# A change to a kernel

A Trainium2 kernel in raw Bass. Each change is traced through the code before it is run; then its result is given, and at the end why.

## The inputs

From the reference program:

~~~python
kernel_name = 'mk_audio_tower_d1_tok_audfeat512_r4_3da636'
_drawn_inputs = setup_inputs
def setup_inputs(seed: int=0):
    np.random.seed(seed)
    _w = jnp.asarray
    def _rec_inputs():
        import jax
        import jax.numpy as jnp
        _rk = jax.random.key(seed)
        x = -0.000392918 + 0.999932 * jax.random.normal(jax.random.fold_in(_rk, 1), (64, 125, 128), jnp.float32)
        return x
    x = _rec_inputs()
    def _L0_tok_setup():
        import jax, jax.numpy as jnp
        import numpy as np
        from jax import lax
        B, T, D = (32, 256, 128)
        UNITS, WINDOW = (128, 3)
        key = jax.random.key(seed)
        k1, k2 = jax.random.split(key)
        x = jax.random.normal(k1, (B, T, D), dtype=jnp.float32)
        kernel = jax.random.normal(k2, (WINDOW, D, UNITS * 3), dtype=jnp.float32) * 0.05
        return {'x': x, 'kernel': kernel}
    _L0_tok_all = _L0_tok_setup()
    _L0_tok_in = {k: v for k, v in _L0_tok_all.items() if k in ('kernel',)}
    del _L0_tok_all
    def _L0_attn_setup():
        import jax, jax.numpy as jnp
        import numpy as np
        BATCH, SEQ, CH, ORDER = (4, 2048, 128, 64)
        def _rtf_kernel(A, B, L):
            C = A.shape[0]
            a = jnp.concatenate([jnp.ones((C, 1), A.dtype), A], axis=-1)
            a_f = jnp.fft.rfft(a, n=L, axis=-1)
            b_f = jnp.fft.rfft(B, n=L, axis=-1)
            return jnp.fft.irfft(b_f / a_f, n=L, axis=-1)
        key = jax.random.key(seed)
        k1, k2, k3 = jax.random.split(key, 3)
        x = jax.random.normal(k1, (BATCH, SEQ, CH), dtype=jnp.float32)
        A = 0.01 * jax.random.normal(k2, (CH, ORDER), dtype=jnp.float32)
        B = 0.01 * jax.random.normal(k3, (CH, ORDER), dtype=jnp.float32)
        h0 = jnp.zeros((1,), dtype=jnp.float32)
        return {'x': x, 'A': A, 'B': B, 'h0': h0}
    _L0_attn_all = _L0_attn_setup()
    _L0_attn_in = {k: v for k, v in _L0_attn_all.items() if k in ('A', 'B', 'h0')}
    del _L0_attn_all
    def _L0_ffn_setup():
        import jax, jax.numpy as jnp
        import numpy as np
        TOP_K = 2
        key = jax.random.key(seed)
        k1, k2, k3, k4 = jax.random.split(key, 4)
        B, S, D, F, E = (4, 128, 128, 512, 16)
        hidden_states = jax.random.normal(k1, (B, S, D), dtype=jnp.float32)
        gate_weight = jax.random.normal(k2, (E, D), dtype=jnp.float32) * 0.02
        w1 = jax.random.normal(k3, (E, F, D), dtype=jnp.float32) * 0.02
        w2 = jax.random.normal(k4, (E, D, F), dtype=jnp.float32) * 0.02
        return {'hidden_states': hidden_states, 'gate_weight': gate_weight, 'w1': w1, 'w2': w2}
    _L0_ffn_all = _L0_ffn_setup()
    _L0_ffn_in = {k: v for k, v in _L0_ffn_all.items() if k in ('gate_weight', 'w1', 'w2')}
    del _L0_ffn_all
    return {'x': x, 'L0_tok_kernel': _L0_tok_in['kernel'], 'L0_attn_A': _L0_attn_in['A'], 'L0_attn_B': _L0_attn_in['B'], 'L0_attn_h0': _L0_attn_in['h0'], 'L0_ffn_gate_weight': _L0_ffn_in['gate_weight'], 'L0_ffn_w1': _L0_ffn_in['w1'], 'L0_ffn_w2': _L0_ffn_in['w2']}
def setup_inputs(seed=0):
    import zlib
    import numpy as np
    out = dict(_drawn_inputs(seed))
    spreads = {}
    factors = {'L0_attn_A': 5.213}
    for name, (base, spread) in spreads.items():
        noise = np.random.default_rng([zlib.crc32(name.encode()), seed]).standard_normal(out[name].shape)
        drawn = base * np.exp(spread * noise) if base else spread * noise
        out[name] = jnp.asarray(drawn.astype(out[name].dtype))
    for name, factor in factors.items():
        out[name] = (out[name] * factor).astype(out[name].dtype)
    return out
~~~

## The kernel

This version passes the check below. Parts that the changes do not touch are left out, as marked.

~~~python
from contextlib import ExitStack
import numpy as np
import concourse.bass as bass
from concourse import mybir
FP32 = mybir.dt.float32
FP32R = mybir.dt.float32r
BF16 = mybir.dt.bfloat16
I32 = mybir.dt.int32
ALU = mybir.AluOpType
ACT = mybir.ActivationFunctionType
AX = mybir.AxisListType
B, TIN, D = 64, 125, 128
WIN = 3
T = TIN - WIN + 1
ORDER = 64
NF = T // 2 + 1
E, FF = 16, 512
EPS = 1e-5
CB = 4
# ... lines 20 to 32 left out
HB = 8
NHB = B // HB
QB = 16
NQ = B // QB
# ... lines 37 to 39 left out
SLOT = 128
NTOK = B * T
NT = (2 * NTOK + E * (SLOT - 1)) // SLOT
UNROLL = 24
GG = 3
GSLOTS = 8
GBUF = GG * GSLOTS
QA = 2
REGS = 6
NA = -(-(2 * QA * QB * T - E * (SLOT - 1)) // SLOT) // REGS * REGS
NB = NT - NA
# ... lines 51 to 53 left out
OG = 4
ON_ACT = 16
PER_Q = ON_ACT // OG
BITS = 8
PASSES = (NT - REGS - UNROLLED) // UNROLL
assert NT % GG == 0 and UNROLL == GBUF and NT <= 256 and NA <= UNROLLED <= B
# ... lines 60 to 69 stand in the diff
BIAS_HI = 0x4B000000 >> 7
TROW = 128
NEG = -3.0e38
ARENA = 10128
# ... lines 74 to 100 left out
def build(nc, x, wconv, fa, fb, h0, gate, w1, w2, dft, idft, route, match, out, kpad, table):
# ... lines 102 to 106 left out
    def sem(name):
        return ctx.enter_context(nc.semaphore(name))
    with ctx:
# ... lines 110 to 125 left out
        def carve(*dims, dt=FP32):
            n = int(np.prod(dims))
            words = n if dt != BF16 else (n + 1) // 2
            part = arena[:, used[0]:used[0] + words]
            used[0] += words
            assert used[0] <= ARENA, used[0]
            if dt != FP32:
                part = part.bitcast(dt)[:, 0:n]
            if len(dims) == 2:
                part = part.rearrange("p (a b) -> p a b", a=dims[0])
            if len(dims) == 3:
                part = part.rearrange("p (a b c) -> p a b c", a=dims[0], b=dims[1])
# ... lines 138 to 149 left out
        GTs = x2T.rearrange("p k b t -> p (k b t)")[:, 0:2 * GG * SLOT].rearrange("p (k n) -> p k n", k=2)
# ... lines 151 to 161 left out
        bitsT = carve(T, dt=BF16)
# ... lines 163 to 167 left out
        at = used[0]
# ... lines 169 to 184 left out
        eidf = carve(NT // REGS)
# ... lines 186 to 192 left out
        at = E * FF
        OH = BIG[:, at:at + B * E].bitcast(BF16).rearrange("p (q k b e) -> p q k b e", q=NQ, k=2, b=QB)
# ... lines 195 to 208 left out
        ends = gl1[0:E - 1, 3 * B + NT:3 * B + 2 * NT]
# ... lines 210 to 235 left out
        matchb = sb("matchb", [128, OG * 128], BF16)
        identb = sb("identb", [128, 128], BF16)
        samef = sb("samef", [128, 128], BF16)
# ... lines 239 to 242 left out
        iotb = sb("iotb", [128, NT], BF16)
        bmask = sb("bmask", [128, HB])
        onef = sb("onef", [128, 128])
        oner = sb("oner", [128, 128], FP32R)
        P = [pb(f"P{n}") for n in range(8)]
        PG, PX, PH, PR, PW = P[0:3], P[3], (P[4], P[5]), P[5:7], P[7]
        PK = (P[4], P[7], P[7], P[7])
        PT = P[4]
        PRT = P[5]
        XP = (P[0], P[1], P[2], P[3], P[6], P[7])
# ... lines 253 to 263 stand in the diff
        x_in = [sem(f"x_in{n}") for n in range(XBUF)]
        w1_in = [sem(f"w1_in{n}") for n in range(2)]
        w2_in = sem("w2_in")
        kpad_out = sem("kpad_out")
# ... lines 268 to 299 left out
        count_ready = sem("count_ready")
        rank_mm = sem("rank_mm")
        base_mm = sem("base_mm")
        rank_read = sem("rank_read")
# ... lines 304 to 319 left out
        logits_mm = sem("logits_mm")
        route_step = sem("route_step")
# ... lines 322 to 327 left out
        ring_mm = sem("ring_mm")
        bits_mm = sem("bits_mm")
        bitsT_ready = sem("bitsT_ready")
        match_ok = sem("match_ok")
        esum_zero = sem("esum_zero")
        code_mm = sem("code_mm")
        idx_ready = sem("idx_ready")
        ends_ready = sem("ends_ready")
        eid_mm = sem("eid_mm")
# ... lines 337 to 342 stand in the diff
        hsum_mm = sem("hsum_mm")
        y_step = sem("y_step")
        R_ready = sem("R_ready")
        RT_mm = sem("RT_mm")
# ... lines 347 to 361 left out
        def expert_bank(n):
            return XP[n % len(XP)]
# ... lines 364 to 368 left out
        def store(queue, n):
            queue.wait_ge(mixed, n + 1)
            for lo, hi in ((0, SPLIT), (SPLIT, T)):
                queue.dma_start(ov[lo:hi, 4 * n:4 * n + 4], H[lo:hi, 4 * n:4 * n + 4]).then_inc(out_done, 16)
        block = ctx.enter_context(nc.Block())
        @block.sync
        def _(sp):
            def load_x(c):
                for lo, hi in ((0, SPLIT), (SPLIT, TIN)):
                    sp.dma_start(xin[lo:hi, c % XBUF], xr[c, lo:hi]).then_inc(x_in[c % XBUF], 16)
# ... lines 379 to 420 left out
            def write_table(g):
                sp.wait_ge(xn2_act, g + 1)
                sp.wait_ge(xn2_pool, g + 1)
                for lo, hi in ((0, SPLIT), (SPLIT, T)):
                    sp.dma_start(tv[lo:hi, g * QB:(g + 1) * QB],
                                 XN[lo:hi, g * QB:(g + 1) * QB]).then_inc(table_out[g // QA], 16)
            def clear(m, lo, hi):
                sp.wait_ge(ring_mm, W1_AT[m] + 1)
                sp.dma_start(esum[:, lo * FF:hi * FF],
                             bass.AP(table.tensor, 0, [[0, 128], [1, (hi - lo) * FF]])).then_inc(esum_zero, 16)
            for g in range(QA):
# ... lines 432 to 442 stand in the diff
                store(sp, n)
            sp.wait_ge(out_done, 4 * NHB * 16)
        @block.gpsimd
        def _(pool):
            pool.memset(onef[:], 1.0)
# ... lines 448 to 453 left out
            pool.affine_select(out=ident[:], in_=onef[:], compare_op=ALU.is_equal, fill=0.0, base=0,
# ... lines 455 to 474 left out
            nc.gpsimd.tensor_scalar(matchb[:], match_in[:], 1.0, None, ALU.mult).then_inc(match_ok, 1)
# ... lines 476 to 504 left out
            def gather(n, g):
# ... lines 506 to 508 left out
                ).then_inc(gathered[g if g < EARLY_GROUPS else (g - EARLY_GROUPS) % GSLOTS], 16)
            pool.wait_ge(idx_ready, 1)
            pool.wait_ge(table_out[0], 2 * QA * 16)
            pool.wait_ge(zero_out, 32)
            for g, (first, count) in enumerate(GROUPS):
                if g >= EARLY_GROUPS:
                    pool.wait_ge(group_mm, g - (GSLOTS if g >= EARLY_GROUPS + GSLOTS else EARLY_GROUPS) + 1)
                for n in range(first, first + count):
                    if n == QA * QB:
                        pool.wait_ge(table_out[1], 2 * (NQ - QA) * 16)
                    if n == NA:
                        pool.wait_ge(idx_ready, 2)
                    gather(n, g)
            pool.wait_ge(esum_step, NT)
# ... lines 523 to 529 left out
        def _(pe):
            def x_transposes(c, k, nth):
                pe.wait_ge(x_in[k], 32 * (nth + 1))
# ... lines 533 to 561 left out
            def w1_transposes(m):
                e = (m + E // 2) % E
                pe.wait_ge(w1_in[m // (E // 2)], 16)
                pe.wait_ge(ring_read, W1_AT[m] - 1)
                for q in range(4):
                    mm = nc.tensor.transpose(PR[W1_AT[m] % 2][:, q * 128:(q + 1) * 128], w1raw[:, e, q], ident[:])
                mm.then_inc(ring_mm, 1)
            def logits(n):
                pe.wait_ge(ring_read, n + 1)
                bank, at = P[n // 4], (n % 4) * 64
                for q in range(4):
                    mm = nc.tensor.matmul(bank[0:T, at + q * E:at + q * E + WARM], x2T[:, n % 2, q], gateT[:, 0:WARM],
                                          start=True, stop=True)
                mm.then_inc(logits_mm, 1)
            def x2_transposes(n):
                if n >= 2:
                    pe.wait_ge(ring_read, n - 1)
# ... lines 579 to 593 stand in the diff
                pe.wait_ge(mask_ready, q + 1)
                for h in range(2):
# ... lines 596 to 609 stand in the diff
                                     befb[:].unsqueeze(1).to_broadcast([128, 2, 128]), start=False, stop=False)
                nc.tensor.matmul(both[:, :, 128:256], spread(2 * q, T),
                                 samef[:].unsqueeze(1).to_broadcast([128, 2, 128]), start=False, stop=False)
                nc.tensor.matmul(bank[0:T, :], identb[0:T, 0:T], OH[0:T, q].rearrange("p k b e -> p (k b e)"),
                                 start=False, stop=True).then_inc(rank_mm, 1)
                base = P[q][:, 4:6]
                nc.tensor.matmul(base, oneb[0:1, :], biasb[0:1, :], start=True, stop=False)
                for c in range(2 * q):
                    nc.tensor.matmul(base, samef[:], spread(c, 2), start=False, stop=False)
                nc.tensor.matmul(P[q][:, 5:6], samef[:], cntP[:, 2 * q:2 * q + 1], start=False, stop=False)
                nc.tensor.matmul(base, befb[:], cntP[:, 2 * q:2 * q + 2], start=False, stop=True).then_inc(base_mm, 1)
# ... lines 621 to 632 left out
            def bit_transposes(q):
                pe.wait_ge(bits_ready, q + 1)
                if q >= 1:
                    pe.wait_ge(bitsT_ready, q)
                nc.tensor.transpose(PK[q][:, 0:T], bits_f[0:T], ident[0:T, 0:T]).then_inc(bits_mm, 1)
            def matches(q):
                pe.wait_ge(bitsT_ready, q + 1)
                for a in range(PER_Q):
# ... lines 641 to 652 stand in the diff
                    mm = nc.tensor.transpose(P[q][:, h * 128:(h + 1) * 128], Vs[:, h * 128:(h + 1) * 128], ident[:])
                mm.then_inc(VT_mm, 1)
            pe.wait_ge(pool_const, 1)
            keep_warm(PW, 4)
# ... lines 657 to 724 left out
            def totals(nth, chunks):
                for c in range(chunks):
                    mm = nc.tensor.matmul(total_at, samef[:], cntP[:, c:c + 1], start=(c == 0), stop=(c == chunks - 1))
                mm.then_inc(total_mm, 1)
            def tile_base(nth):
                pe.wait_ge(tiles_ready, nth)
                nc.tensor.matmul(base_at, befe[:], tilesb[:, nth - 1:nth], start=True, stop=True).then_inc(tile_base_mm, 1)
            def tile_experts(nth, n):
# ... lines 733 to 739 stand in the diff
                        pe.wait_ge(HB_ready, before + 2 * c + k + 1)
                        mm = nc.tensor.matmul(bank[:, 0:HBs.shape[-1]], part[:, c], HBs[:, k, c],
                                              start=(c == 0 and k == 0), stop=(c == chunks - 1 and k == 1))
                mm.then_inc(code_mm, 1)
            def g_transposes(g, landed, sources):
                pe.wait_ge(landed[0], landed[1])
                if not (isinstance(g, int) and g < 1):
                    pe.wait_ge(GT_ready, g)
                for j, src in enumerate(sources):
# ... lines 749 to 754 stand in the diff
                first, count = GROUPS[g]
                slot = g if g < EARLY_GROUPS else (g - EARLY_GROUPS) % GSLOTS
                users = [i for i in range(g + 1) if i == slot or (i >= EARLY_GROUPS and (i - EARLY_GROUPS) % GSLOTS == slot)]
                g_transposes(g, (gathered[slot], 16 * sum(GROUPS[i][1] for i in users)),
                             [row_of(n) for n in range(first, first + count)])
# ... lines 760 to 766 stand in the diff
                    pe.wait_ge(esum_step, n - 5)
                elif n == 4:
                    pe.wait_ge(ring_read, MATCH_AT[NQ - 1, PER_Q - 1] + 1)
                elif n == 5:
# ... lines 771 to 778 stand in the diff
                        pe.wait_ge(eid_ready, 2)
                    load_experts((n // REGS + 1) % 2, n // REGS + 1)
# ... lines 781 to 819 stand in the diff
            pe.wait_ge(VT_ready, 6)
            for c in range(NCHUNK):
                nc.tensor.matmul(count_at, spread(c, 128), samef[:, 0:E], start=(c == 0), stop=(c == NCHUNK - 1))
            totals(2, NCHUNK)
# ... lines 824 to 833 stand in the diff
                expert_of(n)
                if n in RT_AT:
                    pe.wait_ge(R_ready, 1)
                    h = RT_AT.index(n)
                    if h == 0:
                        pe.wait_ge(ring_read, MATCH_AT[NQ - 1, PER_Q - 1] + 1)
                    else:
                        pe.wait_ge(RT_low, h)
                    for k in range(4):
                        b = (4 * h + k) * HB
                        mm = nc.tensor.transpose(PRT[:, k * T:(k + 1) * T],
                                                 L[0:T, b:b + HB].rearrange("p b e -> p (b e)"), ident[0:T, 0:T])
                    mm.then_inc(RT_mm, 1)
            with pe.Fori(0, PASSES) as i:
                for j in range(GSLOTS):
                    n = i * UNROLL + (UNROLLED + j * GG)
                    g = i * GSLOTS + (EARLY_GROUPS + j)
                    slot = (j + 1) % GSLOTS
                    g_transposes(g + 1, (gathered[slot], (i + (j + 1) // GSLOTS) * (16 * GG) + 32 * GG),
                                 rows[slot * GG:(slot + 1) * GG])
                    if j * GG % REGS == 0:
                        load_experts((j * GG // REGS + 1) % 2, i * (UNROLL // REGS) + ((UNROLLED + j * GG) // REGS + 1))
# ... lines 856 to 862 stand in the diff
                    transposes_of(g + 1)
                expert_of(n)
            keep_warm(PT, 8)
            pe.wait_ge(esum_step, NT)
            for e in range(E):
                if e >= 4:
                    pe.wait_ge(y_step, e - 3)
                if e not in in_parts:
                    nc.tensor.matmul(P[e % 4][:, :], onef[:], esum[:, e * FF:(e + 1) * FF],
                                     start=True, stop=True).then_inc(hsum_mm, 1)
                else:
                    k = in_parts.index(e) % 2
                    pe.wait_ge(sum_low, in_parts.index(e) + 1)
                    nc.tensor.matmul(P[e % 4][:, :], oner[:], sumh[:, k], start=True, stop=False)
                    nc.tensor.matmul(P[e % 4][:, :], oner[:], suml[:, k], start=False, stop=True).then_inc(hsum_mm, 1)
# ... lines 878 to 897 left out
        def _(act):
# ... lines 899 to 907 left out
            def copy_xT(c, k, first):
# ... lines 909 to 911 left out
                nc.scalar.copy(xh[:, k], PX[:, 0:XW]).then_inc(xh_ready, 1)
# ... lines 913 to 917 left out
            def copy_w1T(m):
                e = (m + E // 2) % E
                act.wait_ge(ring_mm, W1_AT[m] + 1)
                if m == 0:
                    act.wait_ge(zero_out, 32)
                    act.wait_ge(match_ok, 1)
                nc.scalar.copy(w1T[:, e * FF:(e + 1) * FF], PR[W1_AT[m] % 2][:, :]).then_inc(ring_read, 1)
            def filters(q, k, nth):
                act.wait_ge(stage_in[k], 16 * (nth + 1))
# ... lines 927 to 930 left out
                nc.scalar.copy(dst, stage[:, k, :, ::-1]).then_inc(hank_ready, 1)
# ... lines 932 to 937 left out
            nc.scalar.copy(abT[:].rearrange("p a c -> p (a c)"), PW[0:ORDER, 0:256]).then_inc(filt_ev, 1)
# ... lines 939 to 966 left out
            nc.scalar.copy(gateT[:, 0:E], PW[:, 0:E]).then_inc(gateT_ready, 1)
# ... lines 968 to 982 left out
            def copy_x2T(n):
                act.wait_ge(ring_mm, n + 1)
                if n >= 2:
                    act.wait_ge(logits_mm, n - 1)
                nc.scalar.copy(x2T[:, n % 2].rearrange("p b t -> p (b t)"), PR[n % 2][:, 0:4 * T]).then_inc(ring_read, 1)
# ... lines 988 to 995 left out
            def copy_V(q):
# ... lines 997 to 999 left out
                nc.scalar.copy(Vs[:], P[q][:, QW:2 * QW]).then_inc(V_ready, 1)
            def copy_bits(q):
                act.wait_ge(bits_mm, q + 1)
                if q >= 1:
                    act.wait_ge(ring_mm, MATCH_AT[q - 1, PER_Q - 1] + 1)
                nc.scalar.copy(bitsT[:], PK[q][:, 0:T]).then_inc(bitsT_ready, 1)
            def low_onehots(q):
                if q >= 2:
                    act.wait_ge(pick_mm, q - 1)
                for a in range(PER_Q):
                    act.wait_ge(ring_mm, MATCH_AT[q, a] + 1)
# ... lines 1011 to 1022 left out
            for n in range(12, 16):
                if n == 14:
                    code_OH(0)
                for b in mine[per + 2 * (n - 12):per + 2 * (n - 11)]:
# ... lines 1027 to 1052 stand in the diff
                silu(expert_bank(n))
            def silus_past(g):
                copy_of(g + 1)
                for n in range(GROUPS[g - 1][0] + 1 if g else 0, GROUPS[g][0] + 1):
                    silu_of(n)
                    if n in RT_AT:
                        h = RT_AT.index(n)
                        act.wait_ge(RT_mm, h + 1)
# ... lines 1061 to 1080 stand in the diff
                for j in range(GSLOTS):
                    g = i * GSLOTS + (EARLY_GROUPS + j)
# ... lines 1083 to 1090 stand in the diff
                if i >= 2:
                    act.wait_ge(hsum_mm, in_parts[i - 2] + 1)
                nc.scalar.copy(sumh[:, i % 2], esum[:, e * FF:(e + 1) * FF]).then_inc(sum_high, 1)
            act.wait_ge(y_transposed, 1)
            for b in range(HB):
                nc.scalar.mul(yh[:, b], P[4][:, 0:128], bmask[:, b:b + 1]).then_inc(yh_ready, 1)
            for n in range(1, 2 * NHB, 2):
                store(act, n)
        @block.vector
        def _(dve):
            v = nc.vector
            def moments(st, m, ve, done, count, ready):
                v.tensor_tensor(m[:, 1], st[:, :, 1], st[:, :, 4], ALU.subtract)
                v.tensor_tensor(m[:, 2], st[:, :, 2], st[:, :, 5], ALU.add)
                v.tensor_tensor(m[:, 0], st[:, :, 1], st[:, :, 4], ALU.add).then_inc(done, 1)
                dve.wait_ge(done, count + 1)
                v.scalar_tensor_tensor(out=m[:, 1], in0=m[:, 1], scalar=0.25, in1=m[:, 1],
                                       op0=ALU.mult, op1=ALU.mult)
                v.tensor_scalar(m[:, 2], m[:, 2], 1.0 / D, EPS, ALU.mult, ALU.add).then_inc(done, 1)
                dve.wait_ge(done, count + 2)
                v.tensor_scalar(m[:, 0], m[:, 0], 0.5, None, ALU.mult).then_inc(done, 1)
                v.tensor_tensor(ve, m[:, 1], m[:, 2], ALU.add).then_inc(ready, 1)
            def cell(c, k):
                dve.wait_ge(gate_act, 3 * c + 3)
                v.scalar_tensor_tensor(out=cc[:, k], in0=fg[:, k], scalar=-1.0, in1=zg[:, k],
                                       op0=ALU.add, op1=ALU.mult).then_inc(cell_step, 1)
# ... lines 1117 to 1124 left out
            def H_of(c, q):
                at = c * CB + q
# ... lines 1127 to 1134 left out
            def norm(c, k):
                dve.wait_ge(rstd1, c + 1)
                for q in range(CB):
                    at = c * CB + q
# ... lines 1139 to 1190 left out
            v.tensor_scalar(kp[:, T - 1:T], PW[:, T - 1:T], h0c[:, 0:1], None, ALU.add).then_inc(filt_step, 1)
# ... lines 1192 to 1213 left out
            for g in range(NCG):
# ... lines 1215 to 1221 left out
                v.tensor_tensor(hv, hv, gl[0:T, g % 2], ALU.add).then_inc(H_added, 1)
# ... lines 1223 to 1227 left out
            def moments2(g):
# ... lines 1229 to 1233 left out
                v.tensor_tensor(m[:, 0], st[:, :, 1], st[:, :, 4], ALU.add).then_inc(bn2, 1)
# ... lines 1235 to 1237 left out
                v.tensor_scalar(m[:, 2], m[:, 2], 1.0 / D, EPS, ALU.mult, ALU.add).then_inc(bn2, 1)
                dve.wait_ge(bn2, 3 * g + 3)
                v.tensor_tensor(ve2[0:T, qb], m[:, 1], m[:, 2], ALU.add).then_inc(ve2_ready, 1)
            def shift(g):
                dve.wait_ge(rstd2, g + 1)
                qb = slice(g * QB, (g + 1) * QB)
                v.scalar_tensor_tensor(out=nmr[0:T, qb], in0=mm2[0:T, 0, qb], scalar=-1.0, in1=rs2[0:T, qb],
                                       op0=ALU.mult, op1=ALU.mult).then_inc(nmr_ready, 1)
            rs = [0]
            def step(ins):
                rs[0] += 1
                ins.then_inc(route_step, 1)
                dve.wait_ge(route_step, rs[0])
            def top2(q, between):
                def then(ins, i):
                    rs[0] += 1
                    ins.then_inc(route_step, 1)
                    between(i)
                    dve.wait_ge(route_step, rs[0])
                def each(part):
                    return part.unsqueeze(2).to_broadcast([T, QB, E])
                rk = rankb[0:T].unsqueeze(1).to_broadcast([T, QB, E])
                qb = slice(q * QB, (q + 1) * QB)
                given = P[q][0:T, 0:QW].rearrange("p (b e) -> p b e", b=QB)
                rest = LW[0:T, q % 2]
                dve.wait_ge(logits_mm, 4 * q + 4)
                for k, src in enumerate((given, rest)):
                    pick, best, first = OH[0:T, q, k], mx[0:T, k, qb], firstb[0:T, k]
                    then(v.tensor_reduce(best, src, AX.X, ALU.max), 6 * k)
                    then(v.tensor_tensor(pick, src, each(best), ALU.is_equal), 6 * k + 1)
                    then(v.tensor_tensor(pick, pick, rk, ALU.mult), 6 * k + 2)
                    then(v.tensor_reduce(first, pick, AX.X, ALU.max), 6 * k + 3)
                    a = v.tensor_tensor(pick, rk, each(first), ALU.is_equal)
                    then(a, 6 * k + 4)
                    if k == 0:
                        then(v.scalar_tensor_tensor(out=rest, in0=pick, scalar=NEG, in1=given, op0=ALU.mult,
                                                    op1=ALU.add), 5)
                both = mask[0:T, q].rearrange("p (b e) -> p b e", b=QB)
                v.tensor_tensor(both, OH[0:T, q, 0], OH[0:T, q, 1], ALU.add).then_inc(mask_ready, 1)
            def counts(q):
                dve.wait_ge(count_mm, q + 1)
                v.tensor_copy(cntP[:, 2 * q:2 * q + 2], P[q][:, 0:2]).then_inc(count_ready, 1)
            def places(q):
                dve.wait_ge(rank_mm, q + 1)
                rs[0] += 1
                v.tensor_reduce(picked[0:T].rearrange("p (b k) -> p k b", k=2),
                                PK[q][0:T, :].rearrange("p (k b e) -> p k b e", k=2, e=E), AX.X, ALU.max).then_inc(rank_read, 1)
# ... lines 1285 to 1289 left out
                dve.wait_ge(rank_read, q + 1)
# ... lines 1291 to 1318 left out
            def nothing(i):
# ... lines 1320 to 1327 left out
            def more_stats(g):
                def between(i):
                    lo = g * QB + (4 * i + 2) // 3
# ... lines 1331 to 1339 left out
            def tile_counts(nth):
                dve.wait_ge(total_mm, nth)
# ... lines 1342 to 1346 left out
                else:
                    step(v.tensor_copy(tiles_f[:, 1:2], tiles_i[:, 1:2]))
                    v.tensor_tensor(tilesb[:, 1:2], tiles_f[:, 1:2], taken[:], ALU.subtract).then_inc(tiles_ready, 1)
            def tile_ends(n):
                v.scalar_tensor_tensor(out=ends[:, 0:n], in0=iotb[0:E - 1, 0:n], scalar=tend[0:E - 1, 0:1],
                                       in1=pow16[0:E - 1, 0:n], op0=ALU.is_ge, op1=ALU.mult).then_inc(ends_ready, 1)
            def first_list():
                dve.wait_ge(tile_base_mm, 1)
                dve.wait_ge(tiles_ready, 1)
                v.tensor_copy(begin[:], base_at)
# ... lines 1357 to 1363 stand in the diff
                v.tensor_tensor(begin[:], base_at, taken[:], ALU.subtract)
                step(v.tensor_tensor(tend[:], base_at, tilesb[:, 1:2], ALU.add))
                tile_ends(NB)
            def places_in_list(chunks, outside):
                c = slice(0, chunks)
                step(v.tensor_scalar(RX[:, :, c], RhiX[:, :, c], taken[:, 0:1], OUT_OF_LIST, outside, ALU.mult))
                step(v.scalar_tensor_tensor(out=RX[:, :, c], in0=RhiX[:, :, c], scalar=begin[:, 0:1], in1=RX[:, :, c],
                                            op0=ALU.add, op1=ALU.add))
            def tile_onehots(HBs, c):
                n = HBs.shape[-1]
                for k in range(2):
                    v.tensor_scalar(HBs[:, k, c], iotb[:, 0:n], RX[:, k, c:c + 1], code_b[:, c:c + 1],
                                    ALU.is_equal, ALU.mult).then_inc(HB_ready, 1)
            def experts_of_tiles(nth, lo, n):
                dve.wait_ge(eid_mm, nth)
                word = slice(lo // REGS, (lo + n) // REGS)
                step(v.tensor_reduce(eidf[0:1, word], eid_at[:, 0:n].rearrange("p (n k) -> p n k", k=REGS), AX.X, ALU.add))
                v.tensor_copy(eid[0:1, word], eidf[0:1, word]).then_inc(eid_ready, 1)
            def index_list(nth, bank, lo, n):
                dve.wait_ge(code_mm, nth)
                at = idx[:, lo:lo + n]
                step(v.tensor_scalar(at, bank[:, 0:n].bitcast(I32), 16, None, ALU.arith_shift_right))
                v.tensor_scalar(at, at, float((127 - EXPO - 1) * TROW), own_row, ALU.subtract, ALU.max).then_inc(idx_ready, 1)
            words = [dve.alloc_register(f"dve_experts{k}") for k in range(2)]
            place = dve.alloc_register("dve_place")
            def load_experts(parity, block):
                dve.load(words[parity], eid[0:1, bass.ds(block, 1)])
            def accumulate(n, bank, k):
                word = dve.snap(words[k // REGS % 2], min_val=0, max_val=16 ** REGS - 1)
                dve.reg_mov(place, ((word >> (4 * (k % REGS))) & 15) * FF)
                first = dve.snap(place, min_val=0, max_val=(E - 1) * FF)
# ... lines 1395 to 1397 left out
                at = esum[:, bass.ds(first, FF)]
                v.tensor_tensor(at, at, bank[:, :], ALU.add).then_inc(esum_step, 1)
            def add_tile(n):
                if n == 0:
                    dve.wait_ge(esum_zero, 64)
                if n % REGS == 0 and n + REGS < NT:
                    if n + 2 * REGS > NA:
                        dve.wait_ge(eid_ready, 2)
# ... lines 1406 to 1410 left out
            counts(1)
# ... lines 1412 to 1417 left out
            shift(2)
            places(1)
            places_in_list(2 * QA, ALU.is_ge)
            low_onehots(1, 0)
# ... lines 1422 to 1437 stand in the diff
                if i in (7, 9):
                    low_onehots(2, (i - 7) // 2)
            top2(3, between)
            counts(3)
# ... lines 1442 to 1446 left out
            step(v.tensor_scalar(small[:, 0], count_at, 1.0, None, ALU.max))
# ... lines 1448 to 1463 left out
            dve.wait_ge(pick_mm, NQ)
# ... lines 1465 to 1469 left out
            v.tensor_tensor(L[0:T], L[0:T], Ltmp[0:T], ALU.add).then_inc(R_ready, 1)
# ... lines 1471 to 1485 left out
            for e in range(E):
# ... lines 1487 to 1489 left out
                v.tensor_tensor_reduce(out=junk[e % 2], in0=w2_sb[:, e], in1=P[e % 4][:, :], scale=1.0, scalar=0.0,
                                       op0=ALU.mult, op1=ALU.add, accum_out=y[:, e:e + 1]).then_inc(y_step, 1)
            dve.wait_ge(y_step, E)
            v.tensor_tensor(yrep[:], y.unsqueeze(1).to_broadcast([128, HB, E]),
                            small[:, 1].unsqueeze(1).to_broadcast([128, HB, E]), ALU.mult).then_inc(y_step, 1)
# ... lines 1495 to 1501 left out
            for n in range(2 * NHB):
                dve.wait_ge(mix_mm, n + 1)
                hv = H[0:T, 4 * n:4 * (n + 1)].rearrange("p b c -> p (b c)")
                v.tensor_tensor(hv, P[n % 4][0:T, :], hv, ALU.add).then_inc(mixed, 1)
# ... lines 1506 to 1524 left out
~~~

## The check

Each version is built for the chip and then run in the instruction-level simulator with its race detector on. The run must end, and the outputs must be finite and agree with the reference within bounds. A version can fail by a data race, a semaphore race, a deadlock, NaN or inf, wrong values, a read of memory that it has not written, or a refusal by the build. The simulator fills memory that was never written with NaN and refuses most reads of bytes that still belong to an earlier tile.

## Change 1, to the kernel above

~~~diff
--- before.py
+++ after.py
@@ -60,10 +60,12 @@
 assert UNROLLED + PASSES * UNROLL == NT - REGS and UNROLLED % REGS == 0 and UNROLL % (2 * REGS) == 0
 assert E <= 16 and 16 ** REGS <= 2 ** 24 and NT % REGS == 0
 def groups():
-    last = NT - GG
+    last = NT - REGS
     return [(n, GG) for n in range(0, last, GG)] + [(n, 1) for n in range(last, NT)]
 GROUPS = groups()
 EARLY_GROUPS = UNROLLED // GG
+TRIPLES = (NT - REGS) // GG
+assert (NT - REGS) % GG == 0
 SPLIT = 112
 EXPO = 32
 BIAS = 2.0 ** 23
@@ -253,11 +255,13 @@
         total_at, base_at, count_at, eid_at = P[2][:, 400:401], P[2][:, 402:403], P[2][:, 384:384 + E], P[2][0:1, 408:408 + NB]
         W1_AT, MATCH_AT = {}, {}
         at_ring = 2 * NHB
-        for part, q in ((range(0, 4), 0), (range(4, 7), 1), (range(7, E), 2), ((), 3)):
+        for part, q in ((range(0, 2), 0), ((), 1), (range(2, 10), 2), (range(10, 12), 3)):
             for m in part:
                 W1_AT[m], at_ring = at_ring, at_ring + 1
             for a in range(PER_Q):
                 MATCH_AT[q, a], at_ring = at_ring, at_ring + 1
+        for m in range(12, E):
+            W1_AT[m], at_ring = at_ring, at_ring + 1
         const_in = sem("const_in")
         wk_in = [sem(f"wk_in{g}") for g in range(3)]
         ab_in = sem("ab_in")
@@ -337,6 +341,8 @@
         eid_ready = sem("eid_ready")
         gathered = [sem(f"gathered{n}") for n in range(EARLY_GROUPS)]
         group_mm = sem("group_mm")
+        single_transposed = sem("single_transposed")
+        single_mm = sem("single_mm")
         GT_ready = sem("GT_ready")
         silu_done = sem("silu_done")
         esum_step = sem("esum_step")
@@ -432,11 +438,11 @@
                 write_table(g)
             sp.wait_ge(zero_out, 32)
             clear(7, 8, 16)
+            write_table(2)
             clear(11, 0, 4)
+            write_table(3)
             clear(13, 4, 6)
             clear(15, 6, 8)
-            for g in range(QA, NQ):
-                write_table(g)
             sp.wait_ge(group_mm, EARLY_GROUPS)
             sp.dma_start(w2_sb, w2.rearrange("e d f -> d e f")).then_inc(w2_in, 16)
             for n in range(0, 2 * NHB, 2):
@@ -579,15 +585,17 @@
                 for q in range(4):
                     mm = nc.tensor.transpose(PR[n % 2][:, q * T:(q + 1) * T], H[0:T, 4 * n + q], ident[0:T, 0:T])
                 mm.then_inc(ring_mm, 1)
-            def quarter_logits(q):
-                for n in range(4 * q, 4 * q + 4):
-                    x2_transposes(n)
-                    if n >= 1:
-                        logits(n - 1)
-                if q == NQ - 1:
-                    logits(2 * NHB - 1)
             def spread(c, n):
                 return cntP[:, c:c + 1].to_broadcast([128, n])
+            def counts_behind(q, lo, hi):
+                if lo == 0:
+                    pe.wait_ge(count_ready, q)
+                    if q >= 2:
+                        pe.wait_ge(rank_read, q)
+                        pe.wait_ge(bitsT_ready, q)
+                for c in range(lo, hi):
+                    nc.tensor.matmul(PK[q][0:T, :], spread(c, T), samef[:].unsqueeze(1).to_broadcast([128, 4, 128]),
+                                     start=(c == 0), stop=False)
             def ranks(q):
                 bank = PK[q]
                 both = bank[0:T, :].rearrange("p (k n) -> p k n", k=2)
@@ -596,14 +604,8 @@
                     mm = nc.tensor.matmul(P[q][:, h:h + 1], mask[0:T, q, h * 128:(h + 1) * 128], oneb[0:T, 0:1],
                                           start=True, stop=True)
                 mm.then_inc(count_mm, 1)
-                if q >= 2:
-                    pe.wait_ge(rank_read, q)
-                    pe.wait_ge(bitsT_ready, q)
                 nc.tensor.matmul(bank[0:T, :], trib[0:T, 0:T], mask[0:T, q].unsqueeze(1).to_broadcast([T, 2, QW]),
-                                 start=True, stop=False)
-                for c in range(2 * q):
-                    nc.tensor.matmul(bank[0:T, :], spread(c, T), samef[:].unsqueeze(1).to_broadcast([128, 4, 128]),
-                                     start=False, stop=False)
+                                 start=(q == 0), stop=False)
                 pe.wait_ge(count_ready, q + 1)
                 for h in range(2):
                     nc.tensor.matmul(both[:, :, h * 128:(h + 1) * 128], spread(2 * q + h, T),
@@ -641,12 +643,10 @@
                     at = MATCH_AT[q, a]
                     pe.wait_ge(ring_read, at - 1)
                     part = slice(a * OG * BITS, (a + 1) * OG * BITS)
-                    mm = nc.tensor.matmul(PR[at % 2][0:T, :], bitsT[part, :], matchb[part, :],
-                                          start=True, stop=True)
-                    if q < QA:
-                        mm.then_inc(ring_mm, 1)
-                    elif a % 2 == 1:
-                        mm.then_inc(ring_mm, 2)
+                    nc.tensor.matmul(PR[at % 2][0:T, :], bitsT[part, :], matchb[part, :],
+                                     start=True, stop=True).then_inc(ring_mm, 1)
+                    if q == 2 and a >= 1:
+                        counts_behind(3, 2 * (a - 1), 2 * a)
             def pick_transposes(q):
                 pe.wait_ge(V_ready, q + 1)
                 for h in range(2):
@@ -733,7 +733,6 @@
                 pe.wait_ge(ends_ready, nth)
                 nc.tensor.matmul(eid_at[:, 0:n], onef[0:E - 1, 0:1], ends[:, 0:n], start=True, stop=True).then_inc(eid_mm, 1)
             def codes(nth, bank, HBs, chunks, before):
-                pe.wait_ge(eid_ready, nth)
                 for c in range(chunks):
                     pe.wait_ge(VT_ready, c + 1)
                     for k, part in enumerate((VTa, VTb)):
@@ -749,6 +748,8 @@
                     mm = nc.tensor.transpose(PT[:, j * SLOT:(j + 1) * SLOT], src, ident[:])
                 if isinstance(g, int) and g == 0:
                     mm.then_inc(group_mm, 1)
+                elif isinstance(g, int) and g > TRIPLES:
+                    mm.then_inc(single_transposed, 1)
             def transposes_of(g):
                 if g >= len(GROUPS):
                     return
@@ -760,7 +761,7 @@
             words = [pe.alloc_register(f"pe_experts{k}") for k in range(2)]
             def load_experts(parity, block):
                 pe.load(words[parity], eid[0:1, bass.ds(block, 1)])
-            def expert(n, bank, stat, k, opens):
+            def expert(n, bank, stat, k, signal):
                 word = pe.snap(words[k // REGS % 2], min_val=0, max_val=16 ** REGS - 1)
                 e = (word >> (4 * (k % REGS))) & 15
                 if not isinstance(n, int) or n >= len(XP):
@@ -771,8 +772,8 @@
                     pe.wait_ge(idx_ready, 2)
                 mm = nc.tensor.matmul(bank[:, :], stat, w1T[:, bass.ds(e * FF, FF)],
                                       start=True, stop=True)
-                if opens:
-                    mm.then_inc(group_mm, 1)
+                if signal is not None:
+                    mm.then_inc(signal, 1)
             def expert_of(n):
                 if n % REGS == 0 and n + REGS < NT:
                     if n + 2 * REGS > NA:
@@ -781,39 +782,45 @@
                 g = next(i for i, (first, count) in enumerate(GROUPS) if first <= n < first + count)
                 pe.wait_ge(GT_ready, g + 1)
                 j = n - GROUPS[g][0]
-                expert(n, expert_bank(n), GTs[:, g % 2, j * SLOT:(j + 1) * SLOT], n, j == 0)
-            for q in range(3):
-                quarter_logits(q)
-            ranks(0)
-            quarter_logits(3)
+                signal = single_mm if g >= TRIPLES else group_mm if j == 0 else None
+                expert(n, expert_bank(n), GTs[:, g % 2, j * SLOT:(j + 1) * SLOT], n, signal)
+            for n in range(2 * NHB):
+                x2_transposes(n)
+                if n == 11:
+                    ranks(0)
+                if n == 15:
+                    counts_behind(1, 0, 2)
+                if n >= 1:
+                    logits(n - 1)
             ranks(1)
             totals(1, 2 * QA)
-            for m in range(0, 4):
+            logits(2 * NHB - 1)
+            pe.wait_ge(match_ok, 1)
+            for m in range(0, 2):
                 w1_transposes(m)
-            pe.wait_ge(match_ok, 1)
             bit_transposes(0)
+            tile_base(1)
             matches(0)
-            tile_base(1)
-            for m in range(4, 7):
-                w1_transposes(m)
             picks(0)
+            bit_transposes(1)
             pick_transposes(0)
-            bit_transposes(1)
             matches(1)
-            tile_experts(1, NA)
             picks(1)
             pick_transposes(1)
-            for m in range(7, 10):
-                w1_transposes(m)
             codes(1, P[4], HBA, 2 * QA, 0)
-            load_experts(0, 0)
-            for m in range(10, E):
+            counts_behind(2, 0, 4)
+            tile_experts(1, NA)
+            for m in range(2, 8):
                 w1_transposes(m)
             ranks(2)
+            for m in range(8, 10):
+                w1_transposes(m)
             bit_transposes(2)
             matches(2)
             picks(2)
             pick_transposes(2)
+            for m in range(10, 12):
+                w1_transposes(m)
             ranks(3)
             bit_transposes(3)
             matches(3)
@@ -824,10 +831,15 @@
             tile_base(2)
             picks(3)
             pick_transposes(3)
+            for m in range(12, E):
+                w1_transposes(m)
+            pe.wait_ge(idx_ready, 1)
+            transposes_of(0)
+            pe.wait_ge(eid_ready, 1)
+            load_experts(0, 0)
             tile_experts(2, NB)
             codes(2, P[7], HBB, NCHUNK, 4 * QA)
             pe.wait_ge(ring_read, W1_AT[E - 1] + 1)
-            transposes_of(0)
             for n in range(UNROLLED):
                 if n % GG == 0:
                     transposes_of(n // GG + 1)
@@ -856,7 +868,8 @@
                     pe.wait_ge(GT_ready, g + 1)
                     for k in range(GG):
                         at = j * GG + k
-                        expert(n + k, XP[at % len(XP)], GTs[:, (EARLY_GROUPS + j) % 2, k * SLOT:(k + 1) * SLOT], at, k == 0)
+                        expert(n + k, XP[at % len(XP)], GTs[:, (EARLY_GROUPS + j) % 2, k * SLOT:(k + 1) * SLOT], at,
+                               group_mm if k == 0 else None)
             for n in range(NT - REGS, NT):
                 g = next(i for i, (first, count) in enumerate(GROUPS) if first <= n < first + count)
                 if n == GROUPS[g][0]:
@@ -1027,26 +1040,23 @@
                     norm2(b)
                 copy_x2T(n)
             code_OH(1)
-            for m in range(0, 4):
+            for m in range(0, 2):
                 copy_w1T(m)
             copy_bits(0)
             low_onehots(0)
-            for m in range(4, 7):
-                copy_w1T(m)
             copy_V(0)
             copy_bits(1)
             low_onehots(1)
             copy_V(1)
-            for m in range(7, E):
+            for m in range(2, 8):
                 copy_w1T(m)
-            def copy_GT(g, bank, count=GG):
+            def copy_PT(bank, count):
+                nc.scalar.copy(GTs[:, bank, 0:count * SLOT], PT[:, 0:count * SLOT]).then_inc(GT_ready, 1)
+            def copy_GT(g, bank):
                 act.wait_ge(group_mm, g + 1)
-                nc.scalar.copy(GTs[:, bank, 0:count * SLOT], PT[:, 0:count * SLOT]).then_inc(GT_ready, 1)
+                copy_PT(bank, GG)
             def copy_of(g):
-                if g < len(GROUPS):
-                    copy_GT(g, g % 2, GROUPS[g][1])
-                else:
-                    act.wait_ge(group_mm, g + 1)
+                copy_GT(g, g % 2)
             def silu(bank):
                 nc.scalar.activation(bank[:, :], bank[:, :], ACT.Silu).then_inc(silu_done, 1)
             def silu_of(n):
@@ -1061,20 +1071,26 @@
                         nc.scalar.copy(xh[:, h, 0:4 * T], PRT[:, 0:4 * T]).then_inc(RT_high, 1)
             for b in mine[2 * per:3 * per]:
                 norm2(b)
+            for m in range(8, 10):
+                copy_w1T(m)
             code_OH(2)
             copy_bits(2)
             low_onehots(2)
             copy_V(2)
+            for m in range(10, 12):
+                copy_w1T(m)
             for b in mine[3 * per:4 * per]:
                 norm2(b)
             code_OH(3)
             copy_bits(3)
             low_onehots(3)
             copy_V(3)
+            for m in range(12, E):
+                copy_w1T(m)
+            copy_of(0)
             act.wait_ge(diff_ready, 2)
             nc.scalar.activation(wgt[0:T, 1], wgt[0:T, 0], ACT.Sigmoid)
             nc.scalar.activation(wgt[0:T, 2], wgt[0:T, 0], ACT.Sigmoid, scale=-1.0).then_inc(wgt_ready, 1)
-            copy_of(0)
             for g in range(UNROLLED // GG):
                 silus_past(g)
             with act.Fori(0, PASSES) as i:
@@ -1083,8 +1099,15 @@
                     copy_GT(g + 1, (EARLY_GROUPS + j + 1) % 2)
                     for k in range(1 - GG, 1):
                         silu(XP[(j * GG + k) % len(XP)])
-            for g in range((NT - REGS) // GG, len(GROUPS)):
-                silus_past(g)
+            for g in range(TRIPLES, len(GROUPS)):
+                if g + 1 < len(GROUPS):
+                    act.wait_ge(single_transposed, g + 1 - TRIPLES)
+                    copy_PT((g + 1) % 2, 1)
+                if g == TRIPLES:
+                    for n in range(NT - REGS - GG + 1, NT - REGS):
+                        silu_of(n)
+                act.wait_ge(single_mm, g - TRIPLES + 1)
+                silu_of(GROUPS[g][0])
             nc.scalar.copy(oner[:], onef[:])
             act.wait_ge(esum_step, NT)
             for i, e in enumerate(in_parts):
@@ -1357,7 +1380,6 @@
                 step(v.tensor_scalar(left[:], base_at, -1.0, float(NA), ALU.mult, ALU.add))
                 step(v.tensor_scalar(taken[:], left[:], 0.0, tiles_f[:, 0:1], ALU.max, ALU.min))
                 step(v.tensor_tensor(tend[:], begin[:], taken[:], ALU.add))
-                tile_ends(NA)
             def second_list():
                 dve.wait_ge(tile_base_mm, 2)
                 dve.wait_ge(tiles_ready, 2)
@@ -1422,16 +1444,16 @@
             low_onehots(1, 1)
             for c in range(2 * QA):
                 tile_onehots(HBA, c)
-            dve.wait_ge(ends_ready, 1)
-            experts_of_tiles(1, 0, NA)
             placed(0)
             placed(1)
             index_list(1, P[4], 0, NA)
+            shift(3)
+            tile_ends(NA)
+            top2(2, nothing)
+            counts(2)
+            experts_of_tiles(1, 0, NA)
             dve.wait_ge(eid_ready, 1)
             load_experts(0, 0)
-            shift(3)
-            top2(2, nothing)
-            counts(2)
             def between(i):
                 if i == 5:
                     places(2)
~~~

### Trace

1. The hunks in order.
 - `groups()`: `last = NT - REGS`, so the last 6 tiles become single groups; adds `TRIPLES`.
 - `W1_AT`/`MATCH_AT`: ring numbering for PR (P[5], P[6]) and `ring_mm`/`ring_read`.
 - New semaphores `single_transposed`, `single_mm`.
 - SP: `write_table(2)`, `write_table(3)` interleaved with the `clear` calls.
 - PE: `quarter_logits` removed; `counts_behind` added on PK[q]; `ranks` loses waits and matmuls.
 - `matches`: one `ring_mm` increment each, plus `counts_behind(3, ...)`.
 - `codes` loses its `eid_ready` wait; signals split for the singles.
 - PE main order rewritten; ACT order rewritten; ACT tail rewritten; DVE order: `tile_ends(NA)`, `experts_of_tiles` and `load_experts` move later.

2. Constants. T=123, NTOK=64*123=7872, NT=(15744+2032)//128 = 17776//128 = 138. NA: 2*2*16*123=7872; minus 2032 is 5840; ceil /128 = 46; //6*6 = 42. NB=96. UNROLLED+24*PASSES=132 with UNROLLED>=42, at most 64, a multiple of 6: UNROLLED=60 gives PASSES=3. EARLY_GROUPS=20. TRIPLES=132/3=44. GROUPS now has 44 triples plus 6 singles, 50 groups. PASSES cover groups 20..43, whose lookahead transposes group 44 inside the loop.

3. Does the loop's lookahead read the right slot of group 44? In the loop at i=2, j=7, g+1=44, slot 0, wait value (2+1)*48+96 = 240 on `gathered[0]`. Group 44 is now a single, so the users of slot 0 are group 0 (3), then 20, 28, 36 (9), then 44 (1): 13 tiles, 208. A wait for 240 could never be met. Formerly the groups had 45 triples, giving 15 tiles and 240, which matched. The question is whether the loop is really reached for g+1=44 with that wait. For j=7, `i + (j + 1) // GSLOTS` = i+1, so i=2 gives 3*48+96=240. The slot mapping must be checked against the gather: `gathered[g if g < EARLY_GROUPS else (g - EARLY_GROUPS) % GSLOTS]`; group 44 gives 24%8=0.

4. The users of `gathered[0]` are therefore re-counted. Group 0: 3 gathers. Groups 20, 28, 36: 9 gathers. Group 44: one gather, n=132 under `last = NT - REGS = 132`, with count 1. The next group on slot 0 would be 52, which does not exist as 50 groups end at 49. Total 13*16=208. The constant at j=0, i=0 can test the formula: g+1=21, slot 1, value 0+96=96: group 1 (3) plus group 21 (3) is 6*16=96, correct. At i=0, j=7: g+1=28, slot 0, value 48+96=144: groups 0, 20, 28 are 9*16=144, correct. At i=1, j=7: g+1=36, 192: 12*16, correct. At i=2, j=7: 240 against 208.

5. Does a different UNROLLED avoid it? The left-out line defines it; the asserts require `UNROLLED + PASSES * UNROLL == 132`, `NA <= UNROLLED <= B`, so 42..64, and 132-UNROLLED a multiple of 24: 132, 108, 84, 60, 36. Only 60 fits. EARLY_GROUPS=20 is fixed. The diff does not alter the loop header lines `with pe.Fori(0, PASSES) as i:` or the `g_transposes(g + 1, (gathered[slot], ...` call. Before the diff, last = 135: 45 triples plus 3 singles, and group 44 was the triple 132..134; the formula fitted.

6. Could anything else increment `gathered[0]`? The printed gather is the sole printed increment, with 16 per tile. Lines 506 to 508 and 523 to 529 are left out; line 522 is `pool.wait_ge(esum_step, NT)`, which waits for all 138 tiles, so nothing following it on the pool queue can help. The pool loop itself: group 44 waits `group_mm >= 44-8+1 = 37`, then gathers one row block.

7. Would the wait be resolved by the snapshot of `rows[slot * GG:(slot + 1) * GG]`? That transposes three row tiles of slot 0 into PT. Only the semaphore count matters, so the path is whether PE passes `pe.wait_ge(landed[0], landed[1])` in `g_transposes`. With 208 available and 240 demanded it does not.

8. Next, the ring numbering. at_ring starts at 32: m 0,1 at 32,33; matches 0 at 34..37 (PER_Q=4); matches 1 at 38..41; m 2..9 at 42..49; matches 2 at 50..53; m 10,11 at 54,55; matches 3 at 56..59; m 12..15 at 60..63. PE issues in that order: `w1_transposes` 0-1, `matches(0)`, `matches(1)`, 2..7, 8..9, `matches(2)`, 10..11, `matches(3)`, 12..15. ACT copies W1 in the same order, with the low-onehot reads between; the numbering agrees.

9. `clear(7)` reads `ring_mm` at W1_AT[7]+1=48; `clear(11)` at 56, after `write_table(2)`; `write_table(3)` needs norm2 of quarter 3, which ACT issues after `copy_w1T(11)`. PE issues m=11 without needing table 3. `clear(13)` follows. No cycle appears.

10. `counts_behind(3, 0, 2)` inside `matches(2)` at a=1 waits `count_ready >= 3`, `rank_read >= 3`, `bitsT_ready >= 3`. DVE's `places(2)` supplies `rank_read` 3 at step 5 of `top2(3, between)`, and needs `rank_mm` 3, from `ranks(2)`, issued earlier. For q=1 only `count_ready >= 1` is awaited, before PK[1]=P[7] is written. `start=(c == 0)` opens that bank for each, and `start=(q == 0)` in `ranks` follows. These close on the printed lines.

11. ACT tail: for g=44..49 `single_transposed >= g-43` wants 1..5; PE increments when g > 44, that is for 45..49, five increments. `single_mm` gets six. `copy_of(44)` occurs in the loop through `copy_GT(g + 1)`, waiting `group_mm >= 45`; increments are 1 for group 0 and one per triple 0..43, 45 in all. That counts right, but it stands downstream of the PE wait in step 4.

12. Forecast. The PE wait for 240 on `gathered[0]` in the third pass, j=7, gets at most 13*16=208. It sits before the expert matmuls of group 43, so `esum_step` never reaches 138, and the pool, ACT and DVE wait behind it. The fault holds on every schedule. The other reordered waits traced show no earlier fault, though the left-out lines of DVE and ACT between them limit that check. The version should hang near the end of the dynamic loop.

Verdict before the run: it deadlocks (chance of passing: 4 in 100).

### Result

The version failed with a data race.

~~~text
PsumBankConflict: PSUM bank conflict (core 0): PE WRITE(P2) and the earlier DVE READ(P2) both use PSUM bank 2, partitions 0-31, and nothing orders them: the earlier instruction is DVE instruction #538 and engine PE is only synchronized with DVE instructions through #537.
Prior Instruction I-5793 : DVE TensorReduce wait:S[logits_mm]>=12 out=[dt.float32@arena_set+32:[[10128, 123], [1, 16]]] in=[dt.float32@P2_set:[[512, 123], [16, 16], [1, 16]]] op=AluOpType.max axis=AxisListType.X  update:S[route_step]++1
Current Instruction I-1929 :  PE Matmult wait:S[ends_ready]>=1 out=[dt.float32@P2_set+408:[[512, 1], [1, 42]]] in=[dt.float32@arena_set+842:[[10128, 15], [1, 42]], dt.float32@onef_set:[[128, 15], [1, 1]]] start_tensor_calc=True stop_tensor_calc=True tile_size=(32, 32) tile_position=(0, 0)  update:S[eid_mm]++1
~~~

## Trying a fix

PE's `tile_experts(1, NA)` writes P[2] columns 408 to 449 on `ends_ready` 1 while DVE's `top2(2, nothing)` reads quarter 2's logits there. The change moved `tile_ends(NA)` ahead of `top2`; PE knows DVE only through #537, the read is #538. One slip matches: `experts_of_tiles(1, 0, NA)` reads P[2] after `counts(2)` has released the base matmuls of `ranks(2)`, and `codes` lost the `eid_ready` wait. A repair can signal the ends after `top2`, read before `counts(2)`, and hold PE on `eid_ready`; order suffices. Steps 3 to 6 hold too: the loop wants 240 on `gathered[0]` and gets 208, while three rows are transposed. Counting gathers by `n // GG` supplies all three landings.

~~~diff
--- before.py
+++ after.py
@@ -525,5 +525,5 @@
                     if n == NA:
                         pool.wait_ge(idx_ready, 2)
-                    gather(n, g)
+                    gather(n, n // GG)
             pool.wait_ge(esum_step, NT)
             for i, e in enumerate(in_parts):
@@ -755,7 +755,8 @@
                     return
                 first, count = GROUPS[g]
-                slot = g if g < EARLY_GROUPS else (g - EARLY_GROUPS) % GSLOTS
-                users = [i for i in range(g + 1) if i == slot or (i >= EARLY_GROUPS and (i - EARLY_GROUPS) % GSLOTS == slot)]
-                g_transposes(g, (gathered[slot], 16 * sum(GROUPS[i][1] for i in users)),
+                t = first // GG
+                slot = t if t < EARLY_GROUPS else (t - EARLY_GROUPS) % GSLOTS
+                users = [i for i in range(t + 1) if i == slot or (i >= EARLY_GROUPS and (i - EARLY_GROUPS) % GSLOTS == slot)]
+                g_transposes(g, (gathered[slot], 16 * GG * len(users)),
                              [row_of(n) for n in range(first, first + count)])
             words = [pe.alloc_register(f"pe_experts{k}") for k in range(2)]
@@ -813,4 +814,5 @@
             for m in range(2, 8):
                 w1_transposes(m)
+            pe.wait_ge(eid_ready, 1)
             ranks(2)
             for m in range(8, 10):
@@ -840,4 +842,5 @@
             tile_experts(2, NB)
             codes(2, P[7], HBB, NCHUNK, 4 * QA)
+            pe.wait_ge(eid_ready, 2)
             pe.wait_ge(ring_read, W1_AT[E - 1] + 1)
             for n in range(UNROLLED):
@@ -1449,8 +1452,8 @@
             index_list(1, P[4], 0, NA)
             shift(3)
+            top2(2, nothing)
             tile_ends(NA)
-            top2(2, nothing)
+            experts_of_tiles(1, 0, NA)
             counts(2)
-            experts_of_tiles(1, 0, NA)
             dve.wait_ge(eid_ready, 1)
             load_experts(0, 0)
~~~

Both `eid_at` reads now lie between PE's write and its next writes to P[2], and neither new wait depends on later PE work in the printed order. Tiles 132 to 134 bring `gathered[0]` to 240, tiles 135 to 137 bring `gathered[1]` to 240; pool needs at most `group_mm` 42, reached before the loop's last wait. The left-out `gather` body and the large reordering of ACT and DVE could still hide another race, which keeps the odds moderate. Chance of passing: 66 in 100.

The patched version passed the check.

The run confirms that the five edits together pass; it was not run on a chip. It tests none of them alone, so the `gathered` deadlock and the need for the second `eid_ready` wait are not shown by a run. One sentence of the try is wrong: the change did not move `tile_ends(NA)` ahead of `top2`. It already stood ahead of it, in `first_list`, and the change moved it later, to just before `top2`. What went behind `top2` is `experts_of_tiles(1, 0, NA)` with its wait for `eid_mm`. The patch cures the conflict by order and keeps the change. It gives up some overlap: `ranks(2)` now waits for the first expert list, and tile 135 for the gathers of tiles 136 and 137.

## Why change 1 failed

The rule is from the message and the Trainium skill's PSUM page: two engines on one bank and quadrant at once collide whatever the columns, and here the columns are disjoint. That page measured wrong data for readers colliding with a TensorE write, so on a chip the reduce could read wrong data if the two overlap in time; that overlap was not run.

Before the change, `experts_of_tiles(1, 0, NA)` made DVE wait for `eid_mm` before `top2(2, nothing)`, and `codes` held PE on `eid_ready` before `ranks(2)`.

The trace in hindsight. Step 1 listed that `tile_ends(NA)`, `experts_of_tiles` and `load_experts` move later, but no later step visited it. Step 12 then assumed that "The other reordered waits traced show no earlier fault". The definition of `eid_at` and the line `given = P[q][0:T, 0:QW]` both name P[2] for this quarter, and the new DVE order has no `eid_mm` wait between the signal and the reduce. Those printed lines show the overlap before the run.

Steps 8 and 9 also use wrong ring numbers. `NHB = B // HB` is 8, so `at_ring = 2 * NHB` starts at 16, not 32. `clear(7)` therefore waits for `ring_mm` 32 and `clear(11)` for 40, not 48 and 56. Every number shifts by the same 16, so the order that step 8 compares is unchanged.

The count behind the hang forecast, in steps 3 to 6, holds: 208 against 240. The race ended the failing run first, and the patched version mends both, so no run showed the hang itself. Step 7 says that "Only the semaphore count matters". That is likely too narrow: tiles 133 and 134 are likely gathered into the other two rows that the loop transposes, depending on the left-out `row_of`. A wait lowered to 208 on `gathered[0]` would then leave those gathers unordered with the reads. The patched version keeps the wait at 240 and makes it cover all three.

To carry over. When a signal, or the wait that answers it, is moved past other work on its queue, check which PSUM bank the waiting engine then reads or writes against the reads and writes that now follow the signal on the other engine. Compare bank and quadrant, not columns.
